# A change to a kernel

A Trainium2 kernel in raw Bass. Each change is traced through the code before it is run; then its result is given, and at the end why.

## The inputs

From the reference program:

~~~python
kernel_name = 'mk_adaln_d1_jaxref_r4_db5dc2'
_drawn_inputs = setup_inputs
def setup_inputs(seed: int=0):
    np.random.seed(seed)
    _w = jnp.asarray
    def _L0_attn_setup():
        import jax, jax.numpy as jnp
        import numpy as np
        NEG_INF = -1e+30
        key = jax.random.key(seed)
        k1, k2, k3 = jax.random.split(key, 3)
        B, S, D, H = (4, 512, 256, 16)
        dk = D // H
        x = jax.random.normal(k1, (B, S, D), dtype=jnp.float32)
        bound = 1.0 / np.sqrt(D)
        W_qkv = jax.random.uniform(k2, (3, H, dk, D), dtype=jnp.float32, minval=-bound, maxval=bound)
        W_o = jax.random.uniform(k3, (D, H * dk), dtype=jnp.float32, minval=-bound, maxval=bound)
        return {'x': x, 'W_qkv': W_qkv, 'W_o': W_o}
    _L0_attn_in = _L0_attn_setup()
    def _L0_ffn_setup():
        import jax, jax.numpy as jnp
        import numpy as np
        N_EMBD = 256
        EXPERT_SIZES = [(4, 256), (4, 512)]
        TOP_K = 2
        B, S = (1, 512)
        WIDTHS = []
        for count, size in EXPERT_SIZES:
            WIDTHS += [size] * count
        OFFSETS = np.concatenate([[0], np.cumsum(WIDTHS)]).astype(np.int64)
        E = len(WIDTHS)
        TOTAL_W = int(OFFSETS[-1])
        MAX_W = max(WIDTHS)
        def _stack_experts(w1, w2):
            W1e, W2e = ([], [])
            for e in range(E):
                off, wd = (int(OFFSETS[e]), WIDTHS[e])
                pad = MAX_W - wd
                W1e.append(jnp.pad(w1[:, off:off + wd], ((0, 0), (0, pad))))
                W2e.append(jnp.pad(w2[off:off + wd, :], ((0, pad), (0, 0))))
            return (jnp.stack(W1e), jnp.stack(W2e))
        key = jax.random.key(seed)
        k1, k2, k3, k4 = jax.random.split(key, 4)
        x = jax.random.normal(k1, (B, S, N_EMBD), jnp.float32)
        router_w = jax.random.normal(k2, (E, N_EMBD), jnp.float32) * 0.02
        w1 = jax.random.truncated_normal(k3, -3.0, 3.0, (N_EMBD, TOTAL_W), jnp.float32) * 0.02
        w2 = jax.random.truncated_normal(k4, -3.0, 3.0, (TOTAL_W, N_EMBD), jnp.float32) * 0.02
        return {'x': x, 'router_w': router_w, 'w1': w1, 'w2': w2}
    _L0_ffn_in = _L0_ffn_setup()
    _L0_c = _w((lambda *s: np.random.randn(*s).astype(np.float32) * 0.05)(4, 256))
    _L0_wmod = _w((lambda *s: np.random.randn(*s).astype(np.float32) * 0.05)(256, 6 * 256) * 256 ** (-0.5))
    _d = {'L0_attn_x': _L0_attn_in['x'], 'L0_attn_W_qkv': _L0_attn_in['W_qkv'], 'L0_attn_W_o': _L0_attn_in['W_o'], 'L0_ffn_router_w': _L0_ffn_in['router_w'], 'L0_ffn_w1': _L0_ffn_in['w1'], 'L0_ffn_w2': _L0_ffn_in['w2'], 'L0_c': _L0_c, 'L0_wmod': _L0_wmod}
    _x0 = _d['L0_attn_x']
    _d['L0_attn_x'] = jax.random.normal(jax.random.fold_in(jax.random.key(seed), 1), (4, 2048, 256), dtype=_x0.dtype)
    del _x0
    return _d
def setup_inputs(seed=0):
    import zlib
    import numpy as np
    out = dict(_drawn_inputs(seed))
    spreads = {}
    factors = {'L0_attn_W_qkv': 8.0,
     'L0_attn_W_o': 8.0,
     'L0_ffn_router_w': 7.796,
     'L0_ffn_w1': 7.461,
     'L0_ffn_w2': 6.823,
     'L0_c': 5.581,
     'L0_wmod': 5.455}
    for name, (base, spread) in spreads.items():
        noise = np.random.default_rng([zlib.crc32(name.encode()), seed]).standard_normal(out[name].shape)
        drawn = base * np.exp(spread * noise) if base else spread * noise
        out[name] = jnp.asarray(drawn.astype(out[name].dtype))
    for name, factor in factors.items():
        out[name] = (out[name] * factor).astype(out[name].dtype)
    return out
~~~

## The kernel

This version passes the check below. Parts that the changes do not touch are left out, as marked.

~~~python
from contextlib import ExitStack
import concourse.bass as bass
from concourse import mybir
F32 = mybir.dt.float32
F32R = mybir.dt.float32r
BF16 = mybir.dt.bfloat16
ALU = mybir.AluOpType
ACT = mybir.ActivationFunctionType
AX = mybir.AxisListType
P = 128
B, S, D, H = 4, 2048, 256, 16
DK = D // H
T = B * S
KK = D // P
TB = 512
TT = TB // P
NBLK = T // TB
BPB = S // TB
SCALE = DK ** -0.5
EPS = 1e-5
NEG = -1e30
HG = 4
NG = B * H // HG
QT = S // P
PARTS = 3
STACK = 6 * DK
PAIR = 2
HP = HG // PAIR
HALF = P // PAIR
VW = 2 * DK
WIDTHS = [256] * 4 + [512] * 4
E = len(WIDTHS)
FT = [w // P for w in WIDTHS]
NW = sum(FT)
EXPERT = [e for e in range(E) for _ in range(FT[e])]
FIRST_W = [sum(FT[:e]) for e in range(E)]
UNITS = [(j, kt, max(0, kt - TT * j) * P) for j in range(BPB) for kt in range(TT * (j + 1))]
NU = len(UNITS)
NS = HG * NU
DIAG = [kt >= TT * j for j, kt, _ in UNITS]
UNITS_TO = [TT * (j + 1) * (j + 2) // 2 for j in range(BPB)]
FIRST = 1
LAG = 2
POOL_LO = [w for w in range(NW) if w % 3 == 2]
QK_BEFORE = 1
HIGH_AFTER = 2
HB = 4
MIX_LAG = 4
OUT_AT = 1
RANKS = {20: range(0, 2), 21: range(2, 4), 22: range(4, 6), 24: range(6, E)}
INVERSE = (1, 2, 4, 6)
CONTEXTS, PROJECT = 8, 8
GATE, RESIDUAL, STATISTICS, NORMALISE, TRANSPOSE = 10, 12, 13, 14, 15
MODULATE, LOW, ROUTE, SHARES = 17, 18, 18, 24
HF = 4
SB = 3
PB = 4
CW = 512
CK = S // CW
CHUNKS = [
    (hp, t, k0, min(CW, P * (t + 1) - k0), k0 + CW >= P * (t + 1))
    for hp in range(HP) for t in range(QT) for k0 in range(0, P * (t + 1), CW)
]
STACKS = [
    (0, 3, 0, 1, 3 * DK), (0, 1, 1, 1, DK), (1, 1, 1, 1, DK), (0, 1, 2, 1, DK),
]
FIRST_ROW = [(0, 3 * DK, HALF, HALF + DK), (HALF, HALF + 3 * DK, 0, DK)]
NEG_ROW = (HALF + 2 * DK, 2 * DK)
ROWS = (STACK + PARTS, P)
NC = len(CHUNKS)
def chunk_plan():
    steps = [(n, k) for n in range(PLAN_FIRST, PLAN_LAST) for k in range(POINTS)]
    main_cost = [TB - q0 + STEP_COST for _, _, q0 in UNITS]
    chunk_cost = [w + STEP_COST for *_, w, _ in CHUNKS]
    span, total = sum(main_cost[n] for n, _ in steps), sum(chunk_cost)
    plan, c, done, spent = [[] for _ in range(POINTS * NU)], 0, 0, 0
    for n, k in steps:
        spent += main_cost[n]
        while c < NC and done * span < spent * total:
            plan[POINTS * n + k].append(c)
            done += chunk_cost[c]
            c += 1
    return plan
STEP_COST = 64
POINTS = 2
PLAN_FIRST, PLAN_LAST = 3, NU - 4
PLAN = chunk_plan()
def count_from_first(nc, counts):
    with nc.Block() as block:
        @block.sync
        def _(sp):
            for s in counts[0::4]:
                sp.sem_inc(s, FIRST)
        @block.scalar
        def _(act):
            for s in counts[1::4]:
                act.sem_inc(s, FIRST)
        @block.vector
        def _(dve):
            for s in counts[2::4]:
                dve.sem_inc(s, FIRST)
        @block.gpsimd
        def _(pool):
            for s in counts[3::4]:
                pool.sem_inc(s, FIRST)
    counts.clear()
def wait_apart(engine, semaphore, value, passed):
    engine.wait_ge(semaphore, value)
    engine.sem_inc(passed, 1)
def following(p, i):
    return 1 - p, i + p
def adaln_layer(nc, x, wqkv_t, wo_t, rw_t, w1, w2, c_t, wmod, out):
    q_parts = nc.dram_tensor("q_parts", (D, PARTS, T), BF16, kind="Internal").ap()
    k_parts = nc.dram_tensor("k_parts", (D, PARTS, T), BF16, kind="Internal").ap()
    v_ones = nc.dram_tensor("v_ones", (T, H * VW), F32, kind="Internal").ap()
    contexts = nc.dram_tensor("contexts", (H * VW, T), F32, kind="Internal").ap()
    with ExitStack() as whole:
        def sb(name, shape, dt=F32, at=whole):
            return at.enter_context(nc.sbuf_tensor(name, shape, dt))
        def sem(name):
            return whole.enter_context(nc.semaphore(name))
        counts = []
        def sems(name, n=2):
            made = [sem(f"{name}{k}") for k in range(n)]
            counts.extend(made)
            return made
        ps = whole.enter_context(nc.psum_tensor("ps", [P, 8 * 512], F32))
        def bank(n, count=1):
            return ps[:, n * 512:(n + count) * 512]
# ... lines 130 to 139 left out
def preceding(p, i):
    return 1 - p, i + p - 1
# ... lines 142 to 144 left out
        def sb(name, shape, dt=F32):
            return sb_(name, shape, dt, own)
# ... lines 147 to 184 left out
            def _(sp):
                sp.dma_start(ct[:, :, :], c_t.rearrange("(k p) b -> p k b", p=P)).then_inc(setup_in, 16)
                sp.dma_start(wmod_s[:, :, :], wmod.rearrange("(k p) n -> p k n", p=P)).then_inc(setup_in, 16)
                sp.dma_start(wqkv_s[:, :, :], wqkv_t.rearrange("(k p) n -> p k n", p=P)).then_inc(setup_in, 16)
                def store(p, i):
                    cols = bass.ds((2 * i + p) * TB, TB)
                    for o in range(4):
                        to = (q_parts, k_parts)[o // 2]
                        wait_apart(sp, part3[p], FIRST + 4 * i + o + 1, sp_passed)
                        sp.dma_start(to[P * (o % 2):P * (o % 2 + 1), :, cols],
                                     parts[p][:, o, :, :]).then_inc(stored[p], 16)
                    wait_apart(sp, v_done[p], FIRST + 2 * (i + 1), sp_passed)
                    sp.dma_start(v_ones[cols, :].rearrange("(t p) c -> p t c", p=P),
                                 vt[p][:, :, :, :].rearrange("p t h c -> p t (h c)")).then_inc(stored[p], 16)
                sp.dma_start(wo_s[:, :, :], wo_t.rearrange("(k p) n -> p k n", p=P)).then_inc(w_in, 16)
                sp.dma_start(rw_s[:, :, :], rw_t.rearrange("(k p) n -> p k n", p=P)).then_inc(w_in, 16)
                with sp.Fori(0, NBLK // 2) as i:
                    for p in range(2):
                        store(p, i)
                for p in range(2):
                    sp.wait_ge(stored[p], FIRST + 16 * 5 * NBLK // 2)
            @block.gpsimd
            def _(pool):
                nc.gpsimd.memset(ident[:, :], 0.0).then_inc(id_zero, 1)
                pool.wait_ge(id_zero, 1)
                nc.gpsimd.affine_select(out=ident[:, :], in_=ident[:, :], compare_op=ALU.not_equal, fill=1.0,
                                        base=0, pattern=[[-1, P]], channel_multiplier=1).then_inc(id_done, 1)
                for p in range(2):
                    nc.gpsimd.memset(vt[p][:, :, :, DK:VW], 1.0).then_inc(ones_set, 1)
                pool.wait_ge(wqkv_split, 1)
                nc.gpsimd.tensor_tensor(wqkv_lo[:, :, :], wqkv_s[:, :, :], wqkv_hi[:, :, :].bitcast(F32),
                                        ALU.subtract).then_inc(wqkv_split, 1)
                with pool.Fori(0, NBLK // 2) as i:
                    for p in range(2):
                        for k in range(KK):
                            pool.wait_ge(ht_high[p], FIRST + KK * i + k + 1)
                            nc.gpsimd.tensor_tensor(ht_lo[p][:, k, :], ht[p][:, k, :],
                                                    ht_hi[p][:, k, :].bitcast(F32), ALU.subtract
                                                    ).then_inc(ht_low[p], 1)
            @block.scalar
            def _(act):
                def load(p, i):
                    act.wait_ge(xn_done[p], FIRST + TT * i)
                    src = x[bass.ds((2 * i + p) * TB, TB), :].rearrange("(t p) d -> p t d", p=P)
                    act.dma_start(xin[p][:, :, :], src).then_inc(x_in[p], 16)
# ... lines 230 to 240 left out
                def part_2(p, i, o):
                    act.wait_ge(rest1[p], FIRST + 4 * i + o + 1)
                    nc.scalar.activation(parts[p][:, o, 1, :], rest[:, o, :], ACT.Copy).then_inc(part2[p], 1)
# ... lines 244 to 252 left out
                def root(p, i):
                    act.wait_ge(stat_done[p], FIRST + 9 * (i + 1))
                    nc.scalar.activation(rstd[p][:, :], rstd[p][:, :], ACT.Sqrt).then_inc(rooted[p], 1)
                def step(p, i, more=True, ahead=True, loads=True):
                    if loads:
                        load(1 - p, i + p + 1)
                    part_1(p, i, 0)
                    for o in range(1, 4):
                        part_1(p, i, o)
                        part_2(p, i, o - 1)
                        if o == HIGH_AFTER and more:
                            high_parts(*following(p, i))
                    if ahead:
                        root(p, i + 1)
                    part_2(p, i, 3)
                    for half in range(2):
                        values(p, i, half)
# ... lines 270 to 346 left out
                def step(p, i, b, more=True, ahead=True):
                    rest_1(p, i, 0)
                    if more:
                        modulate(*following(p, i), b)
                    rest_1(p, i, 1)
                    part_3(p, i, 0)
                    if ahead:
                        variance(p, i + 1)
                    rest_1(p, i, 2)
                    part_3(p, i, 1)
                    rest_1(p, i, 3)
                    if ahead:
                        normalise(p, i + 1)
                    part_3(p, i, 2)
                    part_3(p, i, 3)
# ... lines 362 to 431 left out
                def step(p, i, more=True):
                    queries_keys(p, i, range(QK_BEFORE))
                    if more:
                        transposes(*following(p, i))
                    queries_keys(p, i, range(QK_BEFORE, 4))
                    values(p, i)
# ... lines 438 to 444 left out
def block2(nc, sb_, sem, sems, counts, bank, q_parts, k_parts, v_ones, contexts, ident):
    with ExitStack() as own:
        def sb(name, shape, dt=F32):
            return sb_(name, shape, dt, own)
        qs = [sb(f"qs{p}", [P, HG, S], BF16) for p in range(2)]
        ks = [sb(f"ks{p}", [P, HG, S], BF16) for p in range(2)]
        vs = [sb(f"vs{p}", [P, QT, HG, VW]) for p in range(2)]
        probs = [sb(f"probs{k}", [P, HG, TB]) for k in range(PB)]
        after_key = sb("after_key", [P, PAIR, P])
        after_query = sb("after_query", [P, PAIR, P])
# ... lines 455 to 459 left out
        neg_rest = sb("neg_rest", [HG * QT, P])
        causal_b = sb("causal_b", [P, P], BF16)
        ident_b = sb("ident_b", [P, P], BF16)
        maxima = [sb(f"maxima{p}", [P, PAIR, HP, QT]) for p in range(2)]
        chunk_max = sb("chunk_max", [P, PAIR, HP, QT, CK])
        neg = [sb(f"neg{p}", [HG * QT, PARTS, P], BF16) for p in range(2)]
        ctx_out = [sb(f"ctx_out{k}", [P, TB]) for k in range(2)]
        tables_zero, tables_set = sem("tables_zero"), sem("tables_set")
        tables_b, chunks_low = sem("tables_b"), sem("chunks_low")
        ones_set, ones_in, spare_zero = sem("k_ones_set"), sem("k_ones_in"), sem("spare_zero")
        heads_in = [sems(f"heads_in{p}_", HG) for p in range(2)]
        v_in = sems("v_in")
        max_mm, max_done = sems("max_mm"), sems("max_done")
        max_all, max_t = sems("max_all"), sems("max_t")
        neg_done, neg_in = sems("neg_done"), sems("neg_in")
        s_mm, exp_done = sems("s_mm"), sems("exp_done")
        pv_mm, ctx_done = sems("pv_mm"), sems("ctx_done")
        ctx_stored = sems("ctx_stored")
        last = NG // 2 - 1
        def place(p, i):
            per = B * H // HG // B
            return (2 * i + p) // per if isinstance(i, int) else i // (per // 2), (i % (per // 2)) * 2 + p
        def rows_of(g, n=HALF):
            return slice(g * HALF, g * HALF + n)
        sp_passed, pe_passed = (sem(f"{n}_passed_a") for n in ("sp", "pe"))
        count_from_first(nc, counts)
        with nc.Block() as block:
            @block.sync
            def _(sp):
                def load(p, i):
                    b, hg = place(p, i)
                    wait_apart(sp, s_mm[p], FIRST + NS * i, sp_passed)
                    for h in range(HG):
                        rows = bass.ds((hg * HG + h) * DK, DK)
                        toks = bass.ds(b * S, S)
                        for r0, (qn, n, kn, _, height) in zip(FIRST_ROW[h % PAIR], STACKS):
                            sp.dma_start(qs[p][r0:r0 + height, h, :], q_parts[rows, qn:qn + n, toks]
                                         ).then_inc(heads_in[p][h], 16)
                            sp.dma_start(ks[p][r0:r0 + height, h, :],
                                         k_parts[rows, kn:kn + 1, toks].to_broadcast([DK, n, S])
                                         ).then_inc(heads_in[p][h], 16)
                def load_v(p, i):
                    b, hg = place(p, i)
                    wait_apart(sp, pv_mm[p], FIRST + NU * i, sp_passed)
                    src = v_ones[bass.ds(b * S, S), bass.ds(hg * (HG * VW), HG * VW)]
                    sp.dma_start(vs[p][:, :, :, :].rearrange("p t h c -> p t (h c)"),
                                 src.rearrange("(t p) c -> p t c", p=P)).then_inc(v_in[p], 16)
                def store(p, i, j):
                    b, hg = place(p, i)
                    wait_apart(sp, ctx_done[p], FIRST + BPB * i + j + 1, sp_passed)
                    sp.dma_start(contexts[bass.ds(hg * P, P), bass.ds(b * S + j * TB, TB)],
                                 ctx_out[j % 2][:, :]).then_inc(ctx_stored[j % 2], 16)
                def row_of_tokens(side, g, n):
                    r = NEG_ROW[g] + n
                    return side[r:r + 1, g::PAIR, :].rearrange("a h (t c) -> a h t c", c=P)
                def put_neg(p, i):
                    wait_apart(sp, neg_done[p], FIRST + 4 * (i + 1), sp_passed)
                    for g in range(PAIR):
                        for n in range(PARTS):
                            for hp in range(HP):
                                rows = slice((g * HP + hp) * QT, (g * HP + hp + 1) * QT)
                                sp.dma_start(row_of_tokens(qs[p], g, n)[:, hp], neg[p][rows, n, :]
                                             ).then_inc(neg_in[p], 16)
                def put_ones():
                    sp.wait_ge(ones_set, 1)
                    sp.wait_ge(spare_zero, 4)
                    for p in range(2):
                        for g in range(PAIR):
                            for n in range(PARTS):
                                for hp in range(HP):
                                    sp.dma_start(row_of_tokens(ks[p], g, n)[:, hp], ones[0:QT, :]).then_inc(ones_in, 16)
                def step(p, i, before=True, more=True):
                    if more:
                        load(*following(p, i))
                    if before:
                        store(*preceding(p, i), BPB - 1)
                    if more:
                        load_v(*following(p, i))
                    for j in range(BPB - 1):
                        store(p, i, j)
                    if more:
                        put_neg(*following(p, i))
                load(0, 0)
                load_v(0, 0)
                put_ones()
                put_neg(0, 0)
                step(0, 0, before=False)
                with sp.Fori(0, last) as i:
                    step(1, i)
                    step(0, i + 1)
                step(1, last, more=False)
                store(1, last, BPB - 1)
                for k in range(2):
                    sp.wait_ge(ctx_stored[k], FIRST + 16 * NG * BPB // 2)
            @block.gpsimd
            def _(pool):
                nc.gpsimd.memset(after_key[:, :, :], 0.0).then_inc(tables_zero, 1)
                nc.gpsimd.memset(diagonal[:, :], 0.0).then_inc(tables_zero, 1)
                nc.gpsimd.memset(after_query[:, :, :], 0.0).then_inc(tables_zero, 1)
                pool.wait_ge(tables_zero, 3)
                for g in range(PAIR):
                    own_rows = slice(g * HALF, (g + 1) * HALF)
                    nc.gpsimd.affine_select(out=diagonal[own_rows, :], in_=diagonal[own_rows, :],
                                            compare_op=ALU.not_equal, fill=1.0, base=0, pattern=[[-1, HALF]],
                                            channel_multiplier=1).then_inc(tables_set, 1)
                    for half in range(PAIR):
                        nc.gpsimd.affine_select(out=after_key[own_rows, half, :], in_=after_key[own_rows, half, :],
                                                compare_op=ALU.is_ge, fill=NEG, base=half * HALF, pattern=[[-1, P]],
                                                channel_multiplier=1).then_inc(tables_set, 1)
                        nc.gpsimd.affine_select(out=after_query[own_rows, half, :], in_=after_query[own_rows, half, :],
                                                compare_op=ALU.is_ge, fill=NEG, base=-half * HALF, pattern=[[1, P]],
                                                channel_multiplier=-1).then_inc(tables_set, 1)
                nc.gpsimd.memset(ones[:, :], 1.0).then_inc(ones_set, 1)
                pool.wait_ge(tables_set, 5 * PAIR)
                for p in range(2):
                    for side in (qs, ks):
                        nc.gpsimd.memset(side[p][2 * DK:HALF, 1::PAIR, :], 0.0).then_inc(spare_zero, 1)
            @block.scalar
            def _(act):
                def context(p, i, j):
                    act.wait_ge(pv_mm[p], FIRST + NU * i + UNITS_TO[j])
                    act.wait_ge(ctx_stored[j % 2], FIRST + 16 * (4 * i + 2 * p + j // 2))
                    nc.scalar.activation(ctx_out[j % 2][:, :], bank(3), ACT.Copy).then_inc(ctx_done[p], 1)
                def step(p, i, before=True):
                    for u, (j, kt, q0) in enumerate(UNITS):
                        if u >= PB:
                            act.wait_ge(pv_mm[p], FIRST + NU * i + u - PB + 1)
                        elif before:
                            act.wait_ge(pv_mm[1 - p], FIRST + NU * (i + p) + u - PB + 1)
                        for h in range(HG):
                            if h == 2 and u == LAG - 1 and before:
                                context(*preceding(p, i), BPB - 1)
                            if h == 2 and u - LAG + 1 in UNITS_TO:
                                context(p, i, UNITS_TO.index(u - LAG + 1))
                            n = HG * u + h
                            act.wait_ge(s_mm[p], FIRST + NS * i + n + 1)
                            nc.scalar.activation(probs[u % PB][:, h, q0:TB], bank(n % SB)[:, q0:TB], ACT.Exp,
                                                 scale=SCALE).then_inc(exp_done[p], 1)
                step(0, 0, before=False)
                with act.Fori(0, last) as i:
                    step(1, i)
                    step(0, i + 1)
                step(1, last)
                context(1, last, BPB - 1)
            @block.vector
            def _(dve):
                nc.vector.memset(chunk_max[:, :, :, :, :], -3e38).then_inc(chunks_low, 1)
                dve.wait_ge(tables_set, 5 * PAIR)
                nc.vector.tensor_copy(after_key_b[:, :, :], after_key[:, :, :]).then_inc(tables_b, 1)
                for half in range(PAIR):
                    own_rows = slice(half * HALF, (half + 1) * HALF)
                    nc.vector.tensor_copy(causal_b[own_rows, :], after_key[own_rows, half, :]).then_inc(tables_b, 1)
                nc.vector.tensor_copy(ident_b[:, :], ident[:, :]).then_inc(tables_b, 1)
                nc.vector.tensor_copy(diagonal_b[:, :], diagonal[:, :]).then_inc(tables_b, 1)
                nc.vector.tensor_copy(after_query_b[:, :, :], after_query[:, :, :]).then_inc(tables_b, 1)
                dve.wait_ge(chunks_low, 1)
                def maxima_of(p, i):
                    for c, (hp, t, k0, w, _) in enumerate(CHUNKS):
                        if c == 0:
                            dve.wait_ge(max_all[1 - p], FIRST + i + p)
                        dve.wait_ge(max_mm[p], FIRST + NC * i + c + 1)
                        tile = bank(4 + c % 2 * PAIR, PAIR).rearrange("p (g n) -> p g n", g=PAIR)
                        nc.vector.tensor_reduce(chunk_max[:, :, hp, t, k0 // CW], tile[:, :, 0:w], AX.X, ALU.max
                                                ).then_inc(max_done[p], 1)
                    dve.wait_ge(max_done[p], FIRST + NC * (i + 1))
                    nc.vector.tensor_reduce(maxima[p][:, :, :, :], chunk_max[:, :, :, :, :], AX.X, ALU.max
                                            ).then_inc(max_all[p], 1)
                    dve.wait_ge(max_t[p], FIRST + i + 1)
                    dve.wait_ge(neg_in[p], FIRST + 16 * HG * PARTS * i)
                    m = bank(4)[0:HG * QT, 0:P]
                    nc.vector.tensor_scalar(neg[p][:, 0, :], m, -1.0, None, ALU.mult).then_inc(neg_done[p], 1)
                    dve.wait_ge(neg_done[p], FIRST + 4 * i + 1)
                    nc.vector.scalar_tensor_tensor(out=neg_rest[:, :], in0=m, scalar=-1.0, in1=neg[p][:, 0, :],
                                                   op0=ALU.mult, op1=ALU.subtract).then_inc(neg_done[p], 1)
                    dve.wait_ge(neg_done[p], FIRST + 4 * i + 2)
                    nc.vector.tensor_copy(neg[p][:, 1, :], neg_rest[:, :]).then_inc(neg_done[p], 1)
                    dve.wait_ge(neg_done[p], FIRST + 4 * i + 3)
                    nc.vector.tensor_tensor(neg[p][:, 2, :], neg_rest[:, :], neg[p][:, 1, :], ALU.subtract
                                            ).then_inc(neg_done[p], 1)
                maxima_of(0, 0)
                with dve.Fori(0, last) as i:
                    for p in range(2):
                        maxima_of(*following(p, i))
                maxima_of(1, last)
            @block.tensor
            def _(pe):
                pe.wait_ge(tables_b, 6)
# ... lines 647 to 653 left out
                def max_chunk(p, i, c):
                    hp, t, k0, w, diag = CHUNKS[c]
                    if c == 0 or CHUNKS[c - 1][0] != hp:
                        for g in range(PAIR):
                            pe.wait_ge(heads_in[p][hp * PAIR + g], FIRST + 128 * (i + 1))
                    if c >= 2:
                        pe.wait_ge(max_done[p], FIRST + NC * i + c - 1)
                    elif c == 0:
                        pe.wait_ge(neg_done[1 - p], FIRST + 4 * (i + p))
                    outs = [bank(4 + c % 2 * PAIR + g) for g in range(PAIR)]
                    for g in range(PAIR):
                        mm = nc.tensor.matmul(outs[g][:, 0:w], qs[p][rows_of(g), hp * PAIR + g, t * P:(t + 1) * P],
                                              ks[p][rows_of(g), hp * PAIR + g, k0:k0 + w], start=True, stop=not diag)
                    if diag:
                        mm = masks(outs, after_query_b, w - P)
                    mm.then_inc(max_mm[p], 1)
                def max_turn(p, i):
                    wait_apart(pe, max_all[p], FIRST + i + 1, pe_passed)
                    nc.tensor.transpose(bank(4)[0:HG * QT, 0:P], maxima[p][:, :, :, :].rearrange("p g h t -> p (g h t)"),
                                        ident[:, :]).then_inc(max_t[p], 1)
                def score(p, i, u, h):
                    j, kt, q0 = UNITS[u]
                    n = HG * u + h
                    rows = slice(0, ROWS[h % PAIR])
                    if n == 0:
                        pe.wait_ge(neg_in[p], FIRST + 16 * HG * PARTS * (i + 1))
                        pe.wait_ge(exp_done[1 - p], FIRST + NS * (i + p))
                    elif n >= SB:
                        pe.wait_ge(exp_done[p], FIRST + NS * i + n - SB + 1)
                    mm = nc.tensor.matmul(bank(n % SB)[:, q0:TB], ks[p][rows, h, kt * P:(kt + 1) * P],
                                          qs[p][rows, h, j * TB + q0:(j + 1) * TB], start=True, stop=not DIAG[u])
                    if DIAG[u]:
                        mm = nc.tensor.matmul(bank(n % SB)[:, q0:q0 + P], causal_b[:, :], ident_b[:, :],
                                              start=False, stop=True)
                    mm.then_inc(s_mm[p], 1)
                def p_v(p, i, u):
                    j, kt, q0 = UNITS[u]
                    if u == 0:
                        pe.wait_ge(v_in[p], FIRST + 16 * (i + 1))
                        pe.wait_ge(ctx_done[1 - p], FIRST + BPB * (i + p))
                    elif kt == 0:
                        pe.wait_ge(ctx_done[p], FIRST + BPB * i + j)
                    pe.wait_ge(exp_done[p], FIRST + NS * i + HG * (u + 1))
                    for h in range(HG):
                        mm = nc.tensor.matmul(bank(3)[VW * h:VW * (h + 1), q0:TB], vs[p][:, kt, h, :],
                                              probs[u % PB][:, h, q0:TB], start=(kt == 0),
                                              stop=(kt == TT * (j + 1) - 1))
                    mm.then_inc(pv_mm[p], 1)
                def step(p, i, before=True, more=True):
                    def chunks(n):
                        if more:
                            for c in PLAN[n]:
                                max_chunk(*following(p, i), c)
                    for u in range(NU):
                        score(p, i, u, 0)
                        score(p, i, u, 1)
                        chunks(POINTS * u)
                        if u >= LAG:
                            p_v(p, i, u - LAG)
                        elif before:
                            p_v(*preceding(p, i), NU - LAG + u)
                        score(p, i, u, 2)
                        score(p, i, u, 3)
                        chunks(POINTS * u + 1)
                        if more and u == PLAN_LAST + 1:
                            max_turn(*following(p, i))
                for c in range(NC):
                    max_chunk(0, 0, c)
                max_turn(0, 0)
                pe.wait_ge(ones_in, 16 * 2 * HG * PARTS)
                step(0, 0, before=False)
                with pe.Fori(0, last) as i:
                    step(1, i)
                    step(0, i + 1)
                step(1, last, more=False)
                for u in range(NU - LAG, NU):
                    p_v(1, last, u)
def block3(nc, sb_, sem, sems, counts, bank, x, contexts, w1, w2, wo_s, rw_s, ident, mod_t, gates, w_in, out):
    with ExitStack() as own:
        def sb(name, shape, dt=F32):
            return sb_(name, shape, dt, own)
# ... lines 735 to 775 left out
        last = NBLK // 2 - 1
# ... lines 777 to 785 left out
        def staged(q):
            s = stage[q % 2][:, :]
            return s if q < 4 else s.rearrange("p (t n) -> p t n", n=D)
        RS = 3 + 2 * E + 5
        def batch(p, i):
            return (2 * i + p) // BPB if isinstance(i, int) else i // (BPB // 2)
# ... lines 792 to 824 left out
                def store(p, i):
                    wait_apart(sp, final[p], FIRST + 2 * TT * (i + 1), sp_passed)
                    sp.dma_start(out[bass.ds((2 * i + p) * TB, TB), :].rearrange("(t p) d -> p t d", p=P),
                                 res[p][:, :, :]).then_inc(out_done[p], 16)
# ... lines 829 to 852 left out
            def _(pool):
                for q in range(0, len(pieces), 2):
                    low_weights(pool, nc.gpsimd, q)
                def out_tokens(p, i):
                    b = batch(p, i)
                    pool.wait_ge(out_done[p], FIRST + 16 * i)
                    pool.wait_ge(mix_done[p], FIRST + TT * E * (i + 1))
                    for t in range(TT):
                        nc.gpsimd.tensor_tensor(res[p][:, t, :], mix[p][:, t, :],
                                                gates[:, bass.ds(b, 1), D:2 * D].squeeze(1), ALU.mult
                                                ).then_inc(final[p], 1)
                    for t in range(TT):
                        pool.wait_ge(final[p], FIRST + 2 * TT * i + t + 1)
                        nc.gpsimd.tensor_tensor(res[p][:, t, :], res[p][:, t, :], xres[p][:, t, :], ALU.add
                                                ).then_inc(final[p], 1)
                def step(p, i, first=False):
                    for w in POOL_LO:
                        low_part(pool, nc.gpsimd, p, i, w)
                        if w == POOL_LO[OUT_AT] and not first:
                            out_tokens(*preceding(p, i))
                step(0, 0, first=True)
                with pool.Fori(0, last) as i:
                    step(1, i)
                    step(0, i + 1)
                step(1, last)
                out_tokens(1, last)
# ... lines 879 to 892 left out
                def step(p, i, first=False, more=True):
                    for w in range(NW + 1):
                        if w < NW:
                            act.wait_ge(u_mm[p], FIRST + NW * i + w + 1)
                            if w >= HF:
                                act.wait_ge(hid_done[p], FIRST + NW * i + w - HF + 1)
                            elif not first:
                                act.wait_ge(hid_done[1 - p], FIRST + NW * (i + p) + w - HF + 1)
                            nc.scalar.activation(relu[w % HF][:, :], bank(w % 2), ACT.Relu).then_inc(relu_done[p], 1)
                        if w >= 1:
                            v = w - 1
                            act.wait_ge(hid_done[p], FIRST + NW * i + v + 1)
                            if v >= HB:
                                act.wait_ge(d_mm[p], FIRST + NW * i + v - HB + 1)
                            elif not first:
                                act.wait_ge(d_mm[1 - p], FIRST + NW * (i + p) + v - HB + 1)
                            nc.scalar.activation(hid_hi[v % HB][:, :], hid[v % HF][:, :], ACT.Copy
                                                 ).then_inc(hi_done[p], 1)
                        if w == STATISTICS and more:
                            root(*following(p, i))
                        if w == MODULATE and more:
                            high_h2(*following(p, i))
                        if w == ROUTE + 1 and more:
                            router_exp(*following(p, i))
# ... lines 917 to 1157 left out
                def step(p, i, first=False, more=True):
                    nxt = following(p, i)
                    for w in range(NW):
                        if w + 2 < NW:
                            up(p, i, w + 2)
                        elif more:
                            up(*nxt, w + 2 - NW)
                        if w >= 1:
                            down(p, i, w - 1, first)
                        elif not first:
                            down(*preceding(p, i), NW - 1, False)
                        if more and w == PROJECT:
                            project(*nxt)
                        if more and w == TRANSPOSE:
                            transposes(*nxt)
                        if more and w == ROUTE:
                            route(*nxt)
# ... lines 1175 to 1187 left out
def kernel(L0_attn_x, L0_attn_W_qkv, L0_attn_W_o, L0_ffn_router_w, L0_ffn_w1, L0_ffn_w2, L0_c, L0_wmod):
# ... lines 1189 to 1204 left out
    for name, a in laid.items():
        arrays[f"in_{name}"] = np.ascontiguousarray(a)
        args.append(nc.dram_tensor(f"in_{name}", a.shape, F32, kind="ExternalInput").ap())
    args.append(nc.dram_tensor("out_0", (T, D), F32, kind="ExternalOutput").ap())
# ... lines 1209 to 1212 left out
~~~

## The check

Each version is built for the chip and then run in the instruction-level simulator with its race detector on. The run must end, and the outputs must be finite and agree with the reference within bounds. A version can fail by a data race, a semaphore race, a deadlock, NaN or inf, wrong values, a read of memory that it has not written, or a refusal by the build. The simulator fills memory that was never written with NaN and refuses most reads of bytes that still belong to an earlier tile. The race detector takes semaphore waits and drains, with what follows from them, as order. Queue order serves between TensorE's matmuls and transposes, except in the row-tile case below; on another engine it does not order a compute instruction's write after an earlier compute instruction's read, whatever the distance. It also counts as data races, when nothing orders them, two engines on one PSUM bank and 32-partition quadrant, reads included; two matmuls from different row tiles of one tiling mode into one bank and quadrant; and two Pool instructions in which different Q7 cores both read or both write the same 16 partitions, the cores being counted from each operand's start partition. A wait on an engine's compute instruction covers its earlier compute instructions. Most reads of SBUF or PSUM bytes last written under another tensor's name are refused, padding included.

## Change 1, to the kernel above

~~~diff
--- before.py
+++ after.py
@@ -68,23 +68,40 @@
 NEG_ROW = (HALF + 2 * DK, 2 * DK)
 ROWS = (STACK + PARTS, P)
 NC = len(CHUNKS)
+STEP_COST = 64
+POINTS = 2
+TURN = NU - 4
 def chunk_plan():
-    steps = [(n, k) for n in range(PLAN_FIRST, PLAN_LAST) for k in range(POINTS)]
+    steps = [(n, k) for n in range(NU) for k in range(POINTS)]
+    early = [s for s in steps if s[0] < TURN - 1]
+    late = [s for s in steps if s[0] > TURN]
     main_cost = [TB - q0 + STEP_COST for _, _, q0 in UNITS]
     chunk_cost = [w + STEP_COST for *_, w, _ in CHUNKS]
-    span, total = sum(main_cost[n] for n, _ in steps), sum(chunk_cost)
-    plan, c, done, spent = [[] for _ in range(POINTS * NU)], 0, 0, 0
-    for n, k in steps:
-        spent += main_cost[n]
-        while c < NC and done * span < spent * total:
-            plan[POINTS * n + k].append(c)
-            done += chunk_cost[c]
-            c += 1
-    return plan
-STEP_COST = 64
-POINTS = 2
-PLAN_FIRST, PLAN_LAST = 3, NU - 4
-PLAN = chunk_plan()
+    span, total = sum(main_cost[n] for n, _ in early + late), sum(chunk_cost)
+    ahead, share = 0, 0
+    while share * span < total * sum(main_cost[n] for n, _ in late):
+        share += chunk_cost[ahead]
+        ahead += 1
+    plan = [[] for _ in range(POINTS * NU)]
+    for part, order in ((early, range(ahead, NC)), (late, range(ahead))):
+        c, done, spent = order.start, 0, 0
+        part_span, part_total = sum(main_cost[n] for n, _ in part), sum(chunk_cost[c] for c in order)
+        for n, k in part:
+            spent += main_cost[n]
+            while c < order.stop and done * part_span < spent * part_total:
+                plan[POINTS * n + k].append(c)
+                done += chunk_cost[c]
+                c += 1
+        assert c == order.stop
+    return ahead, plan
+AHEAD, PLAN = chunk_plan()
+RING = 3
+def next_group(p, i):
+    return (p + 1) % RING, i + (p + 1) // RING
+def last_group(p, i):
+    return (p - 1) % RING, i + (p - 1) // RING
+def groups_before(p, i):
+    return i + (p + RING - 1) // RING
 def count_from_first(nc, counts):
     with nc.Block() as block:
         @block.sync
@@ -446,9 +463,9 @@
     with ExitStack() as own:
         def sb(name, shape, dt=F32):
             return sb_(name, shape, dt, own)
-        qs = [sb(f"qs{p}", [P, HG, S], BF16) for p in range(2)]
-        ks = [sb(f"ks{p}", [P, HG, S], BF16) for p in range(2)]
-        vs = [sb(f"vs{p}", [P, QT, HG, VW]) for p in range(2)]
+        qs = [sb(f"qs{p}", [P, HG, S], BF16) for p in range(RING)]
+        ks = [sb(f"ks{p}", [P, HG, S], BF16) for p in range(RING)]
+        vs = [sb(f"vs{p}", [P, QT, HG, VW]) for p in range(RING)]
         probs = [sb(f"probs{k}", [P, HG, TB]) for k in range(PB)]
         after_key = sb("after_key", [P, PAIR, P])
         after_query = sb("after_query", [P, PAIR, P])
@@ -460,25 +477,25 @@
         neg_rest = sb("neg_rest", [HG * QT, P])
         causal_b = sb("causal_b", [P, P], BF16)
         ident_b = sb("ident_b", [P, P], BF16)
-        maxima = [sb(f"maxima{p}", [P, PAIR, HP, QT]) for p in range(2)]
+        maxima = [sb(f"maxima{p}", [P, PAIR, HP, QT]) for p in range(RING)]
         chunk_max = sb("chunk_max", [P, PAIR, HP, QT, CK])
-        neg = [sb(f"neg{p}", [HG * QT, PARTS, P], BF16) for p in range(2)]
+        neg = [sb(f"neg{p}", [HG * QT, PARTS, P], BF16) for p in range(RING)]
         ctx_out = [sb(f"ctx_out{k}", [P, TB]) for k in range(2)]
         tables_zero, tables_set = sem("tables_zero"), sem("tables_set")
         tables_b, chunks_low = sem("tables_b"), sem("chunks_low")
         ones_set, ones_in, spare_zero = sem("k_ones_set"), sem("k_ones_in"), sem("spare_zero")
-        heads_in = [sems(f"heads_in{p}_", HG) for p in range(2)]
-        v_in = sems("v_in")
-        max_mm, max_done = sems("max_mm"), sems("max_done")
-        max_all, max_t = sems("max_all"), sems("max_t")
-        neg_done, neg_in = sems("neg_done"), sems("neg_in")
-        s_mm, exp_done = sems("s_mm"), sems("exp_done")
-        pv_mm, ctx_done = sems("pv_mm"), sems("ctx_done")
+        heads_in = [sems(f"heads_in{p}_", HP) for p in range(RING)]
+        v_in = sems("v_in", RING)
+        max_mm, max_done = sems("max_mm", RING), sems("max_done", RING)
+        max_all, max_t = sems("max_all", RING), sems("max_t", RING)
+        neg_done, neg_in = sems("neg_done", RING), sems("neg_in", RING)
+        s_mm, exp_done = sems("s_mm", RING), sems("exp_done", RING)
+        pv_mm, ctx_done = sems("pv_mm", RING), sems("ctx_done", RING)
         ctx_stored = sems("ctx_stored")
-        last = NG // 2 - 1
+        rounds = NG // RING
         def place(p, i):
-            per = B * H // HG // B
-            return (2 * i + p) // per if isinstance(i, int) else i // (per // 2), (i % (per // 2)) * 2 + p
+            per = NG // B
+            return (RING * i + p) // per, (RING * i + p) % per
         def rows_of(g, n=HALF):
             return slice(g * HALF, g * HALF + n)
         sp_passed, pe_passed = (sem(f"{n}_passed_a") for n in ("sp", "pe"))
@@ -494,10 +511,10 @@
                         toks = bass.ds(b * S, S)
                         for r0, (qn, n, kn, _, height) in zip(FIRST_ROW[h % PAIR], STACKS):
                             sp.dma_start(qs[p][r0:r0 + height, h, :], q_parts[rows, qn:qn + n, toks]
-                                         ).then_inc(heads_in[p][h], 16)
+                                         ).then_inc(heads_in[p][h // PAIR], 16)
                             sp.dma_start(ks[p][r0:r0 + height, h, :],
                                          k_parts[rows, kn:kn + 1, toks].to_broadcast([DK, n, S])
-                                         ).then_inc(heads_in[p][h], 16)
+                                         ).then_inc(heads_in[p][h // PAIR], 16)
                 def load_v(p, i):
                     b, hg = place(p, i)
                     wait_apart(sp, pv_mm[p], FIRST + NU * i, sp_passed)
@@ -522,33 +539,38 @@
                                              ).then_inc(neg_in[p], 16)
                 def put_ones():
                     sp.wait_ge(ones_set, 1)
-                    sp.wait_ge(spare_zero, 4)
-                    for p in range(2):
+                    sp.wait_ge(spare_zero, 2 * RING)
+                    for p in range(RING):
                         for g in range(PAIR):
                             for n in range(PARTS):
                                 for hp in range(HP):
                                     sp.dma_start(row_of_tokens(ks[p], g, n)[:, hp], ones[0:QT, :]).then_inc(ones_in, 16)
-                def step(p, i, before=True, more=True):
-                    if more:
-                        load(*following(p, i))
+                def step(p, i, before=True, more=True, ahead=True):
+                    if ahead:
+                        load(*next_group(*next_group(p, i)))
                     if before:
-                        store(*preceding(p, i), BPB - 1)
-                    if more:
-                        load_v(*following(p, i))
+                        store(*last_group(p, i), BPB - 1)
+                    if ahead:
+                        load_v(*next_group(*next_group(p, i)))
                     for j in range(BPB - 1):
                         store(p, i, j)
                     if more:
-                        put_neg(*following(p, i))
+                        put_neg(*next_group(p, i))
                 load(0, 0)
                 load_v(0, 0)
+                load(1, 0)
+                load_v(1, 0)
                 put_ones()
                 put_neg(0, 0)
                 step(0, 0, before=False)
-                with sp.Fori(0, last) as i:
+                with sp.Fori(0, rounds - 1) as i:
                     step(1, i)
+                    step(2, i)
                     step(0, i + 1)
-                step(1, last, more=False)
-                store(1, last, BPB - 1)
+                step(1, rounds - 1)
+                step(2, rounds - 1, ahead=False)
+                step(0, rounds, more=False, ahead=False)
+                store(0, rounds, BPB - 1)
                 for k in range(2):
                     sp.wait_ge(ctx_stored[k], FIRST + 16 * NG * BPB // 2)
             @block.gpsimd
@@ -571,24 +593,24 @@
                                                 channel_multiplier=-1).then_inc(tables_set, 1)
                 nc.gpsimd.memset(ones[:, :], 1.0).then_inc(ones_set, 1)
                 pool.wait_ge(tables_set, 5 * PAIR)
-                for p in range(2):
+                for p in range(RING):
                     for side in (qs, ks):
                         nc.gpsimd.memset(side[p][2 * DK:HALF, 1::PAIR, :], 0.0).then_inc(spare_zero, 1)
             @block.scalar
             def _(act):
                 def context(p, i, j):
                     act.wait_ge(pv_mm[p], FIRST + NU * i + UNITS_TO[j])
-                    act.wait_ge(ctx_stored[j % 2], FIRST + 16 * (4 * i + 2 * p + j // 2))
+                    act.wait_ge(ctx_stored[j % 2], FIRST + 16 * (2 * (RING * i + p) + j // 2))
                     nc.scalar.activation(ctx_out[j % 2][:, :], bank(3), ACT.Copy).then_inc(ctx_done[p], 1)
                 def step(p, i, before=True):
                     for u, (j, kt, q0) in enumerate(UNITS):
                         if u >= PB:
                             act.wait_ge(pv_mm[p], FIRST + NU * i + u - PB + 1)
                         elif before:
-                            act.wait_ge(pv_mm[1 - p], FIRST + NU * (i + p) + u - PB + 1)
+                            act.wait_ge(pv_mm[(p - 1) % RING], FIRST + NU * groups_before(p, i) + u - PB + 1)
                         for h in range(HG):
                             if h == 2 and u == LAG - 1 and before:
-                                context(*preceding(p, i), BPB - 1)
+                                context(*last_group(p, i), BPB - 1)
                             if h == 2 and u - LAG + 1 in UNITS_TO:
                                 context(p, i, UNITS_TO.index(u - LAG + 1))
                             n = HG * u + h
@@ -596,11 +618,11 @@
                             nc.scalar.activation(probs[u % PB][:, h, q0:TB], bank(n % SB)[:, q0:TB], ACT.Exp,
                                                  scale=SCALE).then_inc(exp_done[p], 1)
                 step(0, 0, before=False)
-                with act.Fori(0, last) as i:
+                with act.Fori(0, rounds) as i:
                     step(1, i)
+                    step(2, i)
                     step(0, i + 1)
-                step(1, last)
-                context(1, last, BPB - 1)
+                context(0, rounds, BPB - 1)
             @block.vector
             def _(dve):
                 nc.vector.memset(chunk_max[:, :, :, :, :], -3e38).then_inc(chunks_low, 1)
@@ -616,7 +638,7 @@
                 def maxima_of(p, i):
                     for c, (hp, t, k0, w, _) in enumerate(CHUNKS):
                         if c == 0:
-                            dve.wait_ge(max_all[1 - p], FIRST + i + p)
+                            dve.wait_ge(max_all[(p - 1) % RING], FIRST + groups_before(p, i))
                         dve.wait_ge(max_mm[p], FIRST + NC * i + c + 1)
                         tile = bank(4 + c % 2 * PAIR, PAIR).rearrange("p (g n) -> p g n", g=PAIR)
                         nc.vector.tensor_reduce(chunk_max[:, :, hp, t, k0 // CW], tile[:, :, 0:w], AX.X, ALU.max
@@ -637,10 +659,10 @@
                     nc.vector.tensor_tensor(neg[p][:, 2, :], neg_rest[:, :], neg[p][:, 1, :], ALU.subtract
                                             ).then_inc(neg_done[p], 1)
                 maxima_of(0, 0)
-                with dve.Fori(0, last) as i:
-                    for p in range(2):
-                        maxima_of(*following(p, i))
-                maxima_of(1, last)
+                with dve.Fori(0, rounds) as i:
+                    maxima_of(1, i)
+                    maxima_of(2, i)
+                    maxima_of(0, i + 1)
             @block.tensor
             def _(pe):
                 pe.wait_ge(tables_b, 6)
@@ -654,12 +676,11 @@
                 def max_chunk(p, i, c):
                     hp, t, k0, w, diag = CHUNKS[c]
                     if c == 0 or CHUNKS[c - 1][0] != hp:
-                        for g in range(PAIR):
-                            pe.wait_ge(heads_in[p][hp * PAIR + g], FIRST + 128 * (i + 1))
+                        pe.wait_ge(heads_in[p][hp], FIRST + 256 * (i + 1))
                     if c >= 2:
                         pe.wait_ge(max_done[p], FIRST + NC * i + c - 1)
                     elif c == 0:
-                        pe.wait_ge(neg_done[1 - p], FIRST + 4 * (i + p))
+                        pe.wait_ge(neg_done[(p - 1) % RING], FIRST + 4 * groups_before(p, i))
                     outs = [bank(4 + c % 2 * PAIR + g) for g in range(PAIR)]
                     for g in range(PAIR):
                         mm = nc.tensor.matmul(outs[g][:, 0:w], qs[p][rows_of(g), hp * PAIR + g, t * P:(t + 1) * P],
@@ -677,7 +698,7 @@
                     rows = slice(0, ROWS[h % PAIR])
                     if n == 0:
                         pe.wait_ge(neg_in[p], FIRST + 16 * HG * PARTS * (i + 1))
-                        pe.wait_ge(exp_done[1 - p], FIRST + NS * (i + p))
+                        pe.wait_ge(exp_done[(p - 1) % RING], FIRST + NS * groups_before(p, i))
                     elif n >= SB:
                         pe.wait_ge(exp_done[p], FIRST + NS * i + n - SB + 1)
                     mm = nc.tensor.matmul(bank(n % SB)[:, q0:TB], ks[p][rows, h, kt * P:(kt + 1) * P],
@@ -690,7 +711,7 @@
                     j, kt, q0 = UNITS[u]
                     if u == 0:
                         pe.wait_ge(v_in[p], FIRST + 16 * (i + 1))
-                        pe.wait_ge(ctx_done[1 - p], FIRST + BPB * (i + p))
+                        pe.wait_ge(ctx_done[(p - 1) % RING], FIRST + BPB * groups_before(p, i))
                     elif kt == 0:
                         pe.wait_ge(ctx_done[p], FIRST + BPB * i + j)
                     pe.wait_ge(exp_done[p], FIRST + NS * i + HG * (u + 1))
@@ -699,11 +720,15 @@
                                               probs[u % PB][:, h, q0:TB], start=(kt == 0),
                                               stop=(kt == TT * (j + 1) - 1))
                     mm.then_inc(pv_mm[p], 1)
-                def step(p, i, before=True, more=True):
+                def step(p, i, before=True, more=True, ahead=True):
+                    nxt = next_group(p, i)
                     def chunks(n):
-                        if more:
+                        if n < POINTS * TURN and more:
                             for c in PLAN[n]:
-                                max_chunk(*following(p, i), c)
+                                max_chunk(*nxt, c)
+                        if n >= POINTS * TURN and ahead:
+                            for c in PLAN[n]:
+                                max_chunk(*next_group(*nxt), c)
                     for u in range(NU):
                         score(p, i, u, 0)
                         score(p, i, u, 1)
@@ -711,23 +736,28 @@
                         if u >= LAG:
                             p_v(p, i, u - LAG)
                         elif before:
-                            p_v(*preceding(p, i), NU - LAG + u)
+                            p_v(*last_group(p, i), NU - LAG + u)
                         score(p, i, u, 2)
                         score(p, i, u, 3)
                         chunks(POINTS * u + 1)
-                        if more and u == PLAN_LAST + 1:
-                            max_turn(*following(p, i))
+                        if more and u == TURN:
+                            max_turn(*nxt)
                 for c in range(NC):
                     max_chunk(0, 0, c)
                 max_turn(0, 0)
-                pe.wait_ge(ones_in, 16 * 2 * HG * PARTS)
+                for c in range(AHEAD):
+                    max_chunk(1, 0, c)
+                pe.wait_ge(ones_in, 16 * RING * HG * PARTS)
                 step(0, 0, before=False)
-                with pe.Fori(0, last) as i:
+                with pe.Fori(0, rounds - 1) as i:
                     step(1, i)
+                    step(2, i)
                     step(0, i + 1)
-                step(1, last, more=False)
+                step(1, rounds - 1)
+                step(2, rounds - 1, ahead=False)
+                step(0, rounds, more=False, ahead=False)
                 for u in range(NU - LAG, NU):
-                    p_v(1, last, u)
+                    p_v(0, rounds, u)
 def block3(nc, sb_, sem, sems, counts, bank, x, contexts, w1, w2, wo_s, rw_s, ident, mod_t, gates, w_in, out):
     with ExitStack() as own:
         def sb(name, shape, dt=F32):
~~~

### Trace

1. Hunks in order.
 - `chunk_plan` is rewritten. It returns `AHEAD` and `PLAN`, with `TURN = NU - 4`. `RING = 3` and the helpers `next_group`, `last_group`, `groups_before` are new.
 - `qs`, `ks`, `vs`, `maxima`, `neg` go from 2 to 3 buffers. Eleven semaphore families go to 3, and `heads_in` becomes 3 x `HP`.
 - `place` uses `RING * i + p`. `rounds` replaces `last`.
 - SP: loads run two groups ahead; `put_ones` and `spare_zero` cover three buffers; prologue, loop and tail change.
 - Pool: memsets of three `qs`/`ks` pairs.
 - ACT, DVE: previous-group waits and loop trips.
 - PE: the `heads_in` wait, previous-group waits, the split of chunks around `max_turn`, and loops.

2. Constants. `UNITS` has 4+8+12+16 = 40 entries, so NU = 40, NS = 160, TURN = 36. `CHUNKS` has 2 x 40 = 80. NG = 16, `rounds` = 5. Group 3i+p runs from 0 to 15, and 15 is (0, 5).

3. The plan. Late steps are u = 37..39 with costs 448+320+192 = 960, twice 1920. Early steps u = 0..34 cost 17856, twice 35712. Chunk cost is 34816 + 80·64 = 39936. The late share is 39936·1920/37632 ≈ 2038. The first chunks cost 192, 320, 448, 576, 576, summing to 2112, so `AHEAD` = 5. At the last step of each part `spent == part_span`, so the while loop runs until `done == part_total` and the assert holds. The `c` inside `sum(... for c in order)` is local to the generator. Entries for u = 35 and 36 are empty, so all 80 chunks of a group precede its `max_turn` at u = 36.

4. Space. Per partition `qs` takes 4·2048·2 = 16384 bytes, `ks` the same, `vs` 16·4·32·4 = 8192. Three sets make 122880, and `probs` adds 32768: 155648. Visible tables, `ctx_out`, `neg`, `maxima` and `chunk_max` add about 12 KiB, and weights, `gates` and `ident` that outlive the block about 11 KiB if shaped as their uses suggest. That is near 180,000 against about 212,992, though some declarations are left out. Semaphores grow by 11 - 2 = 9; their total cannot be formed from the printed lines.

5. Group coverage. SP preloads 0 and 1, and `step(0, 0)` loads 2. The loop, i = 0..3, runs (1,i), (2,i), (0,i+1) and loads 3i+3, 3i+4, 3i+5, up to 14. `step(1, 4)` loads (0,5) = 15, and `step(2, 4, ahead=False)` still does `put_neg(0, 5)`. PE has the same shape. ACT and DVE loop i = 0..4 and end at (0,5). `last_group(0, i+1)` is (2, i), since -1//3 = -1. Every engine covers 16 groups.

6. `groups_before`: p=0 gives i, p=1 gives i+1, p=2 gives i+4//3 = i+1. For (0, i) the predecessor is (2, i-1), which has finished i times. For p = 1, 2 the predecessor has finished i+1 times. Thus `exp_done`, `ctx_done`, `neg_done`, `max_all` and `pv_mm` waits all ask for the full previous group. The ACT wait for u = 0 asks for 40·before - 3, which is p_v unit 36, the last user of `probs[0]`.

7. `place`: per = 4, giving group//4 and group%4. Is (3i+p)//4 over a loop value usable? The former code already divided and reduced `i` and `i + 1`, and multiplied `2 * i + p`; the new form combines these. Ranges stay at b ≤ 3 and hg ≤ 3, so DMA slices stay in bounds. Register pressure on SP is a build matter that these lines do not settle.

8. `heads_in`: each head gets 4 stacks x 2 DMAs x 16 = 128, two heads per `hp`, 256. PE waits `FIRST + 256 * (i + 1)` at c = 0 and c = 40, the full count. Can a later load blur this? Load (p, i+1) waits `s_mm[p]` at NS·(i+1), after PE passed both waits. At c = 5 no wait is made, but c = 0 was waited on by the same engine.

9. Overwrite of `qs`/`ks`. SP step n loads group n+2 into the buffer of group n-1, after `s_mm` of n-1 is full. Its max chunks are earlier TensorE instructions, covered by that wait. `vs` waits `pv_mm` full for n-1. `put_neg` for group g follows on SP the load that waited for g-3.
 Could `put_neg(n+1)` touch rows max chunks read? Max reads rows 0:64 for even heads and 64:128 for odd ones; neg rows are 96..98 and 32..34. They are disjoint.

10. Unwritten memory in the third buffers. Pool memsets rows 32:64 of odd heads in `qs[2]`, `ks[2]`. SP waits `spare_zero` at 6 = 3·2 before writing ones. There are 3·2·3·2 = 36 DMAs, 576, and PE waits 16·3·12 = 576. Even heads read 99 rows: 96 loaded plus 3. Odd heads read 128: 0..31, 32..34, zeros 35..63, 64..127. All are written, and the early loads touch no memset row.

11. PSUM banks 4..7. Chunk 0 of group n+2 now follows `max_turn(n+1)` within the same step. Can it overwrite bank 4 while DVE reads `m`? It waits `neg_done[(p - 1) % RING]` at 4·groups_before, incremented after both reads of `m`. Chunk 1 uses banks 6 and 7, last read by chunk 79's reduce, covered by the same wait. Chunk c ≥ 2 waits for chunk c-2's reduce, across the step boundary too: c = 5 at u = 0 asks for 80i+4. `max_turn` waits `max_all[p]`.

12. DVE shared buffers. `chunk_max` of group n+2 starts after `max_all` of n+1. `neg_rest` is rewritten after `max_mm` of that group, whose chunk 0 waited for the prior `neg_done`. `neg[p]` waits `neg_in` at 192·i, the 12 DMAs of each earlier use. `maxima[p]` is rewritten after `max_t` of its previous use was waited on.

13. Deadlock. In step n, PE at u = 37 needs `heads_in` of n+2, issued first in SP step n after s_mm of n-1, already reached. It needs `neg_done` of n+1, which needs `max_turn` at u = 36, already issued. DVE does not wait for SP beyond the older `neg_in`. SP step n then needs context(n-1, 3), which ACT runs at u = 1 once PE does p_v units 38 and 39; PE is not waiting for SP there. `put_neg(n+1)` waits only for DVE and earlier stores. In the prologue, chunks 0..4 of group 1 need load(1, 0), issued before `put_ones`, and `neg_done[0]`, from `max_turn(0, 0)`. No cycle.

14. `ctx_stored`: before group g, each parity received 2g stores; the wait is 16·(2(3i+p)+j//2). The end wait 16·16·4/2 = 512 matches. Each store is waited for before its buffer's next context, so DMAs in flight do not mix counts. The Trainium skill's DMA page asks for the full multiple of 16, and every wait uses it.

15. Weighing. The riskiest new access is chunk 0 of group n+2 into bank 4 right after `max_turn(n+1)`; the `neg_done[(p - 1) % RING]` wait closes it. The residual risk lies in unseen totals of semaphores and registers. No fault was found, so a pass is expected.

Verdict before the run: it passes the check (chance of passing: 87 in 100).

### Result

The version passed the check. It also gave the right result on a Trainium2 chip.

## Why change 1 passed

A near version read memory that it had not written, or went out of bounds:

~~~text
RuntimeError: Attempt to read data for sbuf tensor ks2 (id: 47) accessed memory that's potentially conflicting with
  - wqkv_hi (line 136, 
~~~

From that version to this one:

~~~diff
--- before.py
+++ after.py
@@ -540,5 +540,5 @@
                 def put_ones():
                     sp.wait_ge(ones_set, 1)
-                    sp.wait_ge(spare_zero, 4)
+                    sp.wait_ge(spare_zero, 2 * RING)
                     for p in range(RING):
                         for g in range(PAIR):
@@ -594,5 +594,5 @@
                 nc.gpsimd.memset(ones[:, :], 1.0).then_inc(ones_set, 1)
                 pool.wait_ge(tables_set, 5 * PAIR)
-                for p in range(2):
+                for p in range(RING):
                     for side in (qs, ks):
                         nc.gpsimd.memset(side[p][2 * DK:HALF, 1::PAIR, :], 0.0).then_inc(spare_zero, 1)
~~~

The easiest place to break is the third `qs`/`ks` pair. `score` multiplies odd heads over all 128 partitions (`ROWS[1] = P`). The loads fill 0 to 31 and 64 to 127, and the `neg`/`ones` rows fill 32 to 34. Partitions 35 to 63 get data only from `memset(side[p][2 * DK:HALF, 1::PAIR, :], 0.0)`.

With `for p in range(RING)` that memset reaches `qs[2]` and `ks[2]`. SP waits `spare_zero` at `2 * RING` = 6 before writing ones over rows 32 to 34. PE waits `ones_in` at 16·3·12 = 576, which matches 36 DMAs, so the zeros also precede the first `score`.

The near version kept `range(2)` and 4, so nothing wrote rows 35 to 63 of the third pair's odd heads. Its message names `ks2` and bytes conflicting with `wqkv_hi`, a tensor of the previous block. The reader is likely the first odd-head `score` of group 2; the message does not print it.

The deciding rule is the check's: most reads of bytes last written under another tensor's name are refused. Of the other risks, chunk 0 of group n+2 overwrites bank 4 only after `neg_done[(p - 1) % RING]` shows that both reads of `m` have ended.

The trace in hindsight. The forecast was right. Step 10 decided it: it listed every row of the third buffers that `score` reads with its writer and recounted 6 and 576, though step 15 ranked bank 4 as riskier.

Step 6 is false where it says the `pv_mm` waits too "all ask for the full previous group". ACT's bounds for u = 0 to 3 are 40·before - 3 up to 40·before, plus `FIRST`; only u = 3 asks for all. The next sentence of the step gives the right value for u = 0, and each bound covers the last user of its `probs` slot.

Step 4's space sum rested partly on left-out declarations, and step 7 left registers open. The result settles space, semaphore count and registers: the build accepted them.

To carry over. When a ring of buffers grows, check that every one-time initialisation and the wait on its count cover the new member, above all rows that only a memset writes but a full-height matmul reads.
